# A change to a kernel

A Trainium2 kernel in Tile for eight cores. Each change is traced through the code before it is run; then its result is given, and at the end why.

## The inputs

From the reference program:

~~~python
kernel_name = 'mk_adaln_d1_jaxref_r4_e2a5cf'
~~~

The reference program's inputs, by name, type and shape, before any split over the cores:

~~~text
L0_attn_hidden_states: bfloat16 [4, 1024, 256]
L0_attn_Wq: bfloat16 [1024, 256]
L0_attn_Wk: bfloat16 [1024, 256]
L0_attn_Wv: bfloat16 [1024, 256]
L0_attn_Wa: bfloat16 [16, 256]
L0_attn_ba: bfloat16 [16]
L0_attn_Wb: bfloat16 [16, 256]
L0_attn_bb: bfloat16 [16]
L0_attn_conv_q_w: bfloat16 [1024, 1, 4]
L0_attn_conv_q_b: bfloat16 [1024]
L0_attn_conv_k_w: bfloat16 [1024, 1, 4]
L0_attn_conv_k_b: bfloat16 [1024]
L0_attn_conv_v_w: bfloat16 [1024, 1, 4]
L0_attn_conv_v_b: bfloat16 [1024]
L0_attn_Wg: bfloat16 [1024, 256]
L0_attn_bg: bfloat16 [1024]
L0_attn_Wo: bfloat16 [256, 1024]
L0_ffn_router_w: bfloat16 [8, 256]
L0_ffn_w1: bfloat16 [8, 512, 256]
L0_ffn_b1: bfloat16 [8, 512]
L0_ffn_w2: bfloat16 [8, 256, 512]
L0_ffn_b2: bfloat16 [8, 256]
L0_c: bfloat16 [4, 256]
L0_wmod: bfloat16 [256, 1536]
~~~

## The kernel

This version passes the check below.

~~~python
from concourse import mybir
import concourse.bass as bass
from concourse.replica_groups import get_hbm_peer
BF = mybir.dt.bfloat16
F32 = mybir.dt.float32
I32 = mybir.dt.int32
ACT = mybir.ActivationFunctionType
ALU = mybir.AluOpType
AX = mybir.AxisListType
def input_shard_spec():
    ab = ("core_a", "core_b")
    return {
        "L0_attn_hidden_states": (ab, None, None),
        "L0_attn_Wq": ("hbm", None),
        "L0_attn_Wk": ("hbm", None),
        "L0_attn_Wv": ("hbm", None),
        "L0_attn_Wg": ("hbm", None),
        "L0_attn_Wa": ("hbm", None),
        "L0_attn_Wb": ("hbm", None),
        "L0_attn_ba": ("hbm",),
        "L0_attn_bb": ("hbm",),
        "L0_attn_conv_q_w": ("hbm", None, None),
        "L0_attn_conv_k_w": ("hbm", None, None),
        "L0_attn_conv_v_w": ("hbm", None, None),
        "L0_attn_conv_q_b": ("hbm",),
        "L0_attn_conv_k_b": ("hbm",),
        "L0_attn_conv_v_b": ("hbm",),
        "L0_attn_bg": ("hbm",),
        "L0_attn_Wo": (None, "hbm"),
        "L0_c": (ab, None),
    }
CLIP = 5.0
THR = 5.0
XDVE = False
def kernel(tc, ins, outs):
    nc = tc.nc
    V, S, G, T = nc.vector, nc.scalar, nc.gpsimd, nc.tensor
    pid = nc.partition_id()
    x_in = ins["L0_attn_hidden_states"]
    NC_, NP, CH = 16, 4, 64
    U = NC_ * NP
    import contextlib
    es = contextlib.ExitStack()
    cst = es.enter_context(tc.sbuf_pool(name="cst", bufs=1))
    big = es.enter_context(tc.sbuf_pool(name="big", bufs=1))
    wk = es.enter_context(tc.sbuf_pool(name="wk", bufs=2))
    ps = es.enter_context(tc.psum_pool(name="ps", bufs=1))
    def psum(shape, dt=F32, tag="pt"):
        t = ps.tile([128, 512], F32, name=tag, tag=tag, bufs={"pt": 5, "pi": 3}[tag])
        n = 1
        for s in shape[1:]:
            n *= s
        v = t[:] if dt == F32 else t[:].bitcast(dt)
        v = v[:, 0:n]
        if len(shape) == 3:
            v = v.rearrange("p (a b) -> p a b", a=shape[1])
        elif len(shape) == 4:
            v = v.rearrange("p (a b c) -> p a b c", a=shape[1], b=shape[2])
        return v
    def q3(n):
        return ins[f"L0_attn_{n}"].rearrange("(a p) -> a p", p=128)
    crow = cst.tile([2, 128], BF, name="crow")
    nc.scalar.dma_start(out=crow[:], in_=ins["L0_c"][0].rearrange("(a p) -> a p", p=128))
    xt = big.tile([128, 8, 256], BF, name="xt", tag="xt")
    nc.sync.dma_start(out=xt[:, 0:4], in_=x_in[0, 0:512].rearrange("(a p) d -> p a d", p=128))
    wmod = big.tile([128, 2, 1536], BF, name="wmod", tag="sA")
    wmv = ins["L0_wmod"].rearrange("(a p) n -> p a n", p=128)
    nc.sync.dma_start(out=wmod[:, :, 0:512], in_=wmv[:, :, 0:512])
    WT_ = {}
    def load_w(n):
        WT_[n] = big.tile([128, 2, 512], BF, name=f"W{n}T", tag=f"W{n}T")
        nc.sync.dma_start_transpose(out=WT_[n][:], in_=ins[f"L0_attn_W{n}"][:, :])
    load_w("k")
    wab = cst.tile([16, 256], BF, name="wab")
    nc.scalar.dma_start(out=wab[0:8, :], in_=ins["L0_attn_Wa"][:, :])
    nc.scalar.dma_start(out=wab[8:16, :], in_=ins["L0_attn_Wb"][:, :])
    nc.sync.dma_start(out=xt[:, 4:8], in_=x_in[0, 512:1024].rearrange("(a p) d -> p a d", p=128))
    cw = {}
    for n in "kqv":
        cw[n] = cst.tile([128, 4, 4], BF, name=f"cw{n}")
    def load_cw(n):
        nc.sync.dma_start(out=cw[n][:], in_=ins[f"L0_attn_conv_{n}_w"].rearrange("(a p) o k -> p a (o k)", p=128))
    load_cw("k")
    brow = cst.tile([16, 128], BF, name="brow")
    for i, n in ((1, "conv_k_b"), (0, "conv_q_b"), (2, "conv_v_b"), (3, "bg")):
        nc.sync.dma_start(out=brow[4 * i:4 * i + 4, :], in_=q3(n))
    abb = cst.tile([1, 16], BF, name="abb")
    nc.sync.dma_start(out=abb[:, 0:8], in_=ins["L0_attn_ba"].rearrange("(o a) -> o a", o=1))
    nc.sync.dma_start(out=abb[:, 8:16], in_=ins["L0_attn_bb"].rearrange("(o a) -> o a", o=1))
    load_w("q")
    load_cw("q")
    load_w("v")
    load_cw("v")
    nc.sync.dma_start(out=wmod[:, :, 512:1536], in_=wmv[:, :, 512:1536])
    load_w("g")
    rwn = cst.tile([8, 256], BF, name="rwn")
    nc.sync.dma_start(out=rwn[:], in_=ins["L0_ffn_router_w"][:, :])
    b1n = cst.tile([32, 128], BF, name="b1n")
    nc.sync.dma_start(out=b1n[:], in_=ins["L0_ffn_b1"].rearrange("e (a p) -> (e a) p", p=128))
    b2n = cst.tile([8, 256], BF, name="b2n")
    nc.sync.dma_start(out=b2n[:], in_=ins["L0_ffn_b2"][:, :])
    hfi = pid % 2
    xo = []
    for h in range(2):
        xo.append(big.tile([128, 2, 256], BF, name=f"xo{h}"))
        nc.sync.dma_start(out=xo[h][:], in_=x_in[0, bass.ds(hfi * 256 + h * 512, 256), :].rearrange("(a p) d -> p a d", p=128))
    WoT = big.tile([128, 4, 256], BF, name="WoT")
    nc.sync.dma_start_transpose(out=WoT[:], in_=ins["L0_attn_Wo"][:, :])
    w1T = big.tile([128, 8, 2, 512], BF, name="w1T")
    w2a = big.tile([128, 4, 4, 256], BF, name="w2a")
    for e in range(8):
        nc.sync.dma_start_transpose(out=w1T[:, e], in_=ins["L0_ffn_w1"][e])
        if e < 4:
            nc.sync.dma_start_transpose(out=w2a[:, e], in_=ins["L0_ffn_w2"][e])
    w2T = [w2a, None]
    ident = cst.tile([128, 128], BF, name="ident")
    V.memset(ident[:], 0.0)
    G.affine_select(out=ident[:], in_=ident[:], compare_op=ALU.not_equal, fill=1.0, base=0,
                    pattern=[[-1, 128]], channel_multiplier=1)
    identf = cst.tile([128, 128], F32, name="identf")
    V.tensor_copy(identf[:], ident[:])
    id2 = cst.tile([128, 64], BF, name="id2")
    V.tensor_tensor(id2[:], ident[:, 0:64], ident[:, 64:128], op=ALU.add)
    ones = cst.tile([128, 64], BF, name="ones")
    V.memset(ones[:], 1.0)
    zer = cst.tile([128, 64], F32, name="zer")
    V.memset(zer[:], 0.0)
    epsc = cst.tile([128, 1], F32, name="epsc")
    V.memset(epsc[:], 1e-5)
    stmp = cst.tile([128, 32], BF, name="stmp")
    G.memset(stmp[:], 1.0)
    G.affine_select(out=stmp[:], in_=stmp[:], compare_op=ALU.is_ge, fill=0.0, base=0,
                    pattern=[[-4, 32]], channel_multiplier=1)
    G.affine_select(out=stmp[:], in_=stmp[:], compare_op=ALU.is_ge, fill=0.0, base=3,
                    pattern=[[4, 32]], channel_multiplier=-1)
    selc = cst.tile([128, 16], BF, name="selc")
    G.tensor_tensor(selc[:], stmp[:, 0:16], stmp[:, 16:32], op=ALU.add)
    dm = cst.tile([128, 4], F32, name="dm")
    V.tensor_reduce(dm[:], identf[:].rearrange("p (k a) -> p a k", a=4), axis=AX.X, op=ALU.add)
    e63 = cst.tile([128, 2, 64], F32, name="e63")
    V.tensor_copy(e63[:, 0], identf[:, 63:64].to_broadcast([128, 64]))
    V.tensor_copy(e63[:, 1], identf[:, 127:128].to_broadcast([128, 64]))
    def transp(dst, src, rows, cols):
        p = psum([128, rows], BF)
        T.transpose(p[0:cols, 0:rows], src, ident[0:rows, 0:rows])
        V.tensor_copy(dst, p[0:cols, 0:rows])
    cT = cst.tile([128, 2], BF, name="cT")
    csil = cst.tile([2, 128], BF, name="csil")
    S.activation(csil[:], crow[:], ACT.Silu)
    p = psum([128, 2], BF)
    T.transpose(p[:, 0:2], csil[:], ident[0:2, 0:2])
    S.copy(cT[:], p[:, 0:2])
    modc = cst.tile([128, 8], F32, name="modc")
    def mod_cols(i0, whichs):
        mp = psum([128, 4])
        for w_i, which in enumerate(whichs):
            for dt_ in range(2):
                col = which * 256 + dt_ * 128
                for kt in range(2):
                    T.matmul(mp[:, w_i * 2 + dt_:w_i * 2 + dt_ + 1], wmod[:, kt, col:col + 128], cT[:, kt:kt + 1],
                             start=(kt == 0), stop=(kt == 1))
        V.tensor_copy(modc[:, i0:i0 + 4], mp)
        V.tensor_scalar(modc[:, i0 + 2:i0 + 4], modc[:, i0 + 2:i0 + 4], 1.0, None, ALU.add)
    mod_cols(0, [0, 1])
    def layernorm_g(src, nt, dstT, off, sh_i, sc_i):
        mv = wk.tile([128, 8, 2], F32, name="mv")
        for t in range(nt):
            b6 = wk.tile([128, 6], F32, name="b6")
            V.bn_stats(b6[:], src[:, t])
            V.bn_aggr(mv[:, t], b6[:])
        rs = wk.tile([128, 8], F32, name="rs")
        S.activation(rs[:, 0:nt], mv[:, 0:nt, 1], ACT.Sqrt, bias=epsc[:])
        V.reciprocal(rs[:, 0:nt], rs[:, 0:nt])
        h0s = []
        for t in range(nt):
            h0 = wk.tile([128, 256], BF, name="h0", bufs=4)
            V.tensor_scalar(h0[:], src[:, t], mv[:, t, 0:1], rs[:, t:t + 1], ALU.subtract, ALU.mult)
            h0s.append(h0)
        yield
        for t in range(nt):
            h0 = h0s[t]
            p = psum([128, 2, 128], BF)
            for kt in range(2):
                T.transpose(p[:, kt], h0[:, kt * 128:(kt + 1) * 128], ident[:])
            for kt in range(2):
                dst = dstT[:, kt, off + t * 128:off + (t + 1) * 128]
                if kt == 0:
                    S.activation(dst, p[:, kt], ACT.Identity,
                                 bias=modc[:, sh_i + kt:sh_i + kt + 1], scale=modc[:, sc_i + kt:sc_i + kt + 1])
                else:
                    V.tensor_scalar(dst, p[:, kt], modc[:, sc_i + kt:sc_i + kt + 1], modc[:, sh_i + kt:sh_i + kt + 1],
                                    ALU.mult, ALU.add)
    def layernorm_T(*a):
        for _ in layernorm_g(*a):
            pass
    hT = big.tile([128, 2, 1024], BF, name="hT", tag="hT")
    layernorm_T(xt[:, 0:4], 4, hT, 0, 0, 2)
    bcol = cst.tile([128, 16], F32, name="bcol")
    transp(bcol[:], brow[:], 16, 128)
    wabT = cst.tile([128, 2, 2, 2, 4], BF, name="wabT")
    for kt in range(2):
        p = psum([128, 16], BF)
        T.transpose(p[:, 0:16], wab[:, kt * 128:(kt + 1) * 128], ident[0:16, 0:16])
        V.tensor_copy(wabT[:, kt].rearrange("p r a q -> p a q r"), p[:, 0:16].rearrange("p (a q r) -> p a q r", a=2, r=2))
    abbp = cst.tile([1, 2, 2, 4], BF, name="abbp")
    V.tensor_copy(abbp[:].rearrange("p r a q -> p a q r"), abb[:].rearrange("p (a q r) -> p a q r", a=2, r=2))
    KQ = [big.tile([128, 4, 2, 512], BF, name=f"KQ_{h}", tag=f"KQ{h}") for h in range(2)]
    vT = [big.tile([128, 4, 512], BF, name=f"vT_{h}", tag=f"vT{h}") for h in range(2)]
    gT = big.tile([128, 4, 1024], BF, name="gT")
    uT = {}
    for n, tg in (("k", "NG1"), ("q", "BP1"), ("v", "MQ1")):
        uT[n] = big.tile([128, 4, 1028], BF, name=f"u{n}", tag=tg)
        V.memset(uT[n][:, :, 0:3], 0.0)
    dst_of = {"k": lambda ct, hf: KQ[hf][:, ct, 0], "q": lambda ct, hf: KQ[hf][:, ct, 1], "v": lambda ct, hf: vT[hf][:, ct]}
    bi_of = {"q": 0, "k": 1, "v": 2}
    nev = [0]
    def proj_u(n, ct, hf):
        p = psum([128, 512])
        for kt in range(2):
            T.matmul(p, WT_[n][:, kt, ct * 128:(ct + 1) * 128], hT[:, kt, hf * 512:(hf + 1) * 512],
                     start=(kt == 0), stop=(kt == 1))
        d = uT[n][:, ct, 3 + hf * 512:3 + (hf + 1) * 512]
        if hf == 1 or (n == "k" and ct % 2 == 1):
            S.copy(d, p)
        else:
            V.tensor_copy(d, p)
    def make_dg(n):
        dgs = []
        dga = big.tile([128, 4, 4, 128], BF, name=f"dg{n}", tag={"k": "X", "v": "UW", "q": "Y"}[n])
        for ct in range(4):
            dg = dga[:, ct]
            G.tensor_tensor(dg, ident[:].unsqueeze(1).to_broadcast([128, 4, 128]),
                            cw[n][:, ct].unsqueeze(2).to_broadcast([128, 4, 128]), op=ALU.mult)
            dgs.append(dg)
        return dgs
    def conv(n, dgs, ct, hf):
        p = psum([128, 512])
        for j in range(4):
            T.matmul(p, dgs[ct][:, j], uT[n][:, ct, hf * 512 + j:hf * 512 + j + 512], start=(j == 0), stop=(j == 3))
        bi = bi_of[n]
        S.activation(dst_of[n](ct, hf), p, ACT.Silu, bias=bcol[:, bi * 4 + ct:bi * 4 + ct + 1])
    def project(n, hfs, dgs):
        tiles = [(ct, hf) for hf in hfs for ct in range(4)]
        proj_u(n, *tiles[0])
        for i in range(len(tiles)):
            if i + 1 < len(tiles):
                proj_u(n, *tiles[i + 1])
            conv(n, dgs, *tiles[i])
            yield
    def run(g, n=None):
        for i, _ in enumerate(g):
            if n is not None and i + 1 >= n:
                return
    def weave(main, fill, per):
        acc = 0.0
        for _ in main:
            acc += per
            while acc >= 1.0:
                acc -= 1.0
                next(fill, None)
    def chain(*gs):
        for g in gs:
            yield from g
    def project_g(hf):
        for ct in range(4):
            p = psum([128, 512])
            for kt in range(2):
                T.matmul(p, WT_["g"][:, kt, ct * 128:(ct + 1) * 128], hT[:, kt, hf * 512:(hf + 1) * 512],
                         start=(kt == 0), stop=(kt == 1))
            S.activation(gT[:, ct, hf * 512:(hf + 1) * 512], p, ACT.Silu, bias=bcol[:, 12 + ct:13 + ct])
            yield
    dgk = make_dg("k")
    run(project("k", [0], dgk))
    layernorm_T(xt[:, 4:8], 4, hT, 512, 0, 2)
    zp = psum([128, 16, 8])
    for r in range(2):
        for c in range(16):
            for kt in range(2):
                T.matmul(zp[r * 64:(r + 1) * 64, c], hT[:, kt, c * 64:(c + 1) * 64], wabT[:, kt, r].rearrange("p a q -> p (a q)"),
                         start=(kt == 0), stop=(kt == 1))
    zb = psum([128, 8])
    for r in range(2):
        T.matmul(zb[r * 64:(r + 1) * 64], ones[0:1, 0:64], abbp[:, r].rearrange("p a q -> p (a q)"), start=True, stop=True)
    zbs = cst.tile([128, 8], F32, name="zbs")
    V.tensor_copy(zbs[:], zb)
    zs = cst.tile([128, 16, 8], F32, name="zs")
    V.tensor_tensor(zs[:], zp, zbs[:].unsqueeze(1).to_broadcast([128, 16, 8]), op=ALU.add)
    ab = cst.tile([128, 16, 2, 4], F32, name="ab")
    S.activation(ab[:], zs[:].rearrange("p c (a q) -> p c a q", a=2), ACT.Sigmoid)
    al2 = cst.tile([128, 2, 16, 4], F32, name="al2")
    aT = cst.tile([128, 2, 64], F32, name="aT")
    aH = cst.tile([128, 2, 64], BF, name="aH")
    Yx = cst.tile([128, 2, 4, 64], BF, name="Yx")
    GT = cst.tile([64, 2, 64], F32, name="GT")
    YG = cst.tile([64, 2, 4, 64], BF, name="YG")
    Gam = cst.tile([128, 64], F32, name="Gam")
    nGam = cst.tile([128, 64], BF, name="nGam")
    gcb = cst.tile([128, 64], F32, name="gcb")
    def alpha_chain():
        V.tensor_copy(al2[:], ab[:, :, 0].unsqueeze(1).to_broadcast([128, 2, 16, 4]))
        yield
        p = psum([128, 128])
        T.transpose(p, al2[:].rearrange("p a c q -> p (a c q)"), identf[:])
        V.tensor_copy(aT[:].rearrange("p a b -> p (a b)"), p)
        V.tensor_copy(aH[:], aT[:])
        V.tensor_tensor(aH[64:128], aT[64:128], aH[64:128], op=ALU.subtract)
        V.memset(aH[:, :, 0:1], 0.0)
        for r in range(2):
            V.tensor_tensor_scan(GT[:, r], aT[0:64, r], zer[0:64], 1.0, ALU.mult, ALU.add)
        yield
        p = psum([128, 64])
        T.transpose(p, GT[:].rearrange("p a b -> p (a b)"), identf[0:64, 0:64])
        V.tensor_copy(Gam[:], p)
        V.tensor_scalar(nGam[:], Gam[:], -1.0, None, ALU.mult)
        yield
        p = psum([128, 64])
        T.matmul(p, e63[:].rearrange("p a b -> p (a b)"), Gam[:], start=True, stop=True)
        V.tensor_copy(gcb[:], p)
        for r in range(2):
            V.tensor_tensor(Yx[:, r], aH[:, r].unsqueeze(1).to_broadcast([128, 4, 64]),
                            dm[:].unsqueeze(2).to_broadcast([128, 4, 64]), op=ALU.mult)
            V.tensor_tensor(YG[:, r], GT[:, r].unsqueeze(1).to_broadcast([64, 4, 64]),
                            dm[0:64].unsqueeze(2).to_broadcast([64, 4, 64]), op=ALU.mult)
        yield
    nrm = cst.tile([128, 64], F32, name="nrm")
    rw = cst.tile([128, 64], F32, name="rw")
    def norms(h):
        n2 = psum([128, 64])
        for ct in range(4):
            ksq = wk.tile([128, 512], BF, name="ksq", tag="kr")
            kk = KQ[h][:, ct, 0]
            G.tensor_tensor(ksq[:], kk, kk, op=ALU.mult)
            for c in range(8):
                for r in range(2):
                    T.matmul(n2[r * 64:(r + 1) * 64, c * 4 + ct:c * 4 + ct + 1],
                             ksq[r * 64:(r + 1) * 64, c * 64:(c + 1) * 64], ones[r * 64:(r + 1) * 64, 0:1],
                             start=True, stop=True)
            yield
        us = slice(h * 32, (h + 1) * 32)
        S.activation(nrm[:, us], n2[:, 0:32], ACT.Sqrt)
        V.tensor_scalar(nrm[:, us], nrm[:, us], 1e-12, None, ALU.max)
        V.reciprocal(rw[:, us], nrm[:, us])
        V.tensor_tensor(rw[:, us], rw[:, us], rw[:, us], op=ALU.mult)
        rv = rw[:, us].rearrange("p (c q) -> p c q", q=4)
        V.tensor_tensor(rv, rv, ab[:, h * 8:(h + 1) * 8, 1], op=ALU.mult)
    zm = {}
    LV = [2, 4, 8, 16, 32]
    mtmp = cst.tile([128, 64], BF, name="mtmp")
    for m in LV:
        mtmp = wk.tile([128, 64], BF, name="mtmp")
        G.memset(mtmp[:], -1.0)
        nb = 64 // m
        v = mtmp[:].rearrange("p (b c) -> p b c", c=m)
        G.affine_select(out=v, in_=v, compare_op=ALU.is_ge, fill=0.0, base=-m,
                        pattern=[[-2 * m, nb], [0, m]], channel_multiplier=1)
        G.affine_select(out=v, in_=v, compare_op=ALU.is_ge, fill=0.0, base=2 * m - 1,
                        pattern=[[2 * m, nb], [0, m]], channel_multiplier=-1)
        z = cst.tile([128, 32], BF, name=f"zm{m}")
        G.tensor_tensor(z[:], mtmp[:, 0:32], mtmp[:, 32:64], op=ALU.add)
        zm[m] = z
    ym = cst.tile([128, 64], BF, name="ym")
    ymt = wk.tile([128, 2, 32, 2], BF, name="ymt")
    G.memset(ymt[:], 0.0)
    yv = ymt[:].rearrange("p a b e -> p (a b) e")
    G.affine_select(out=yv[:, :, 1], in_=yv[:, :, 1], compare_op=ALU.not_equal, fill=-1.0, base=0,
                    pattern=[[-2, 64]], channel_multiplier=1)
    G.tensor_tensor(ym[:].rearrange("p (b e) -> p b e", e=2), ymt[:, 0], ymt[:, 1], op=ALU.add)
    BP, NG, MQ, Dh, AB = ([None, None] for _ in range(5))
    kap = cst.tile([128, 64], F32, name="kap")
    kqd = [nc.dram_tensor(f"kqd{h}", [128, 4, 2, 512], BF) for h in range(2)]
    def gram(h):
        BP[h] = big.tile([128, 32, 3, 64], BF, name=f"BP_{h}", tag=f"BP{h}")
        NG[h] = big.tile([128, 32, 2, 64], BF, name=f"NG_{h}", tag=f"NG{h}")
        MQ[h] = big.tile([128, 32, 2, 64], BF, name=f"MQ_{h}", tag=f"MQ{h}")
        Dh[h] = big.tile([128, 32, 64], BF, name=f"D_{h}", tag=("xt", "vT0")[h])
        AB[h] = big.tile([128, 32, 2, 64], BF, name=f"AB_{h}", tag=("AB0", "KQ0")[h])
        nc.sync.dma_start(out=kqd[h][:, :, :, :], in_=KQ[h][:])
        for cc in range(4):
            c2 = h * 4 + cc
            ul = slice(cc * 8, cc * 8 + 8)
            ug = slice(c2 * 8, c2 * 8 + 8)
            p = psum([128, 2, 256])
            pg = psum([128, 2, 256])
            for k in range(2):
                c = 2 * c2 + k
                for r in range(2):
                    T.matmul(p[r * 64:(r + 1) * 64, k], selc[:, c:c + 1].to_broadcast([128, 64]), Yx[:, r].rearrange("p a b -> p (a b)"),
                             start=True, stop=True)
                    T.matmul(pg[r * 64:(r + 1) * 64, k], selc[0:64, c:c + 1].to_broadcast([64, 64]), YG[:, r].rearrange("p a b -> p (a b)"),
                             start=True, stop=True)
            dw = wk.tile([128, 8, 64], BF, name="dw")
            G.tensor_tensor(dw[:], id2[:].unsqueeze(1).to_broadcast([128, 8, 64]),
                            rw[:, ug].unsqueeze(2).to_broadcast([128, 8, 64]), op=ALU.mult)
            G.tensor_tensor(MQ[h][:, ul, 1], id2[:].unsqueeze(1).to_broadcast([128, 8, 64]),
                            gcb[:, ug].unsqueeze(2).to_broadcast([128, 8, 64]), op=ALU.mult)
            D = Dh[h][:, ul]
            V.tensor_tensor_scan(D.rearrange("p a b -> p (a b)"), p.rearrange("p a b -> p (a b)"),
                                 dw[:].rearrange("p a b -> p (a b)"), 0.0, ALU.mult, ALU.add)
            for k in range(2):
                c = 2 * c2 + k
                cx = slice((cc * 2 + k) * 64, (cc * 2 + k + 1) * 64)
                g = psum([128, 4, 2, 64])
                for q in range(4):
                    for r in range(2):
                        R = slice(r * 64, (r + 1) * 64)
                        T.matmul(g[R, q], KQ[h][R, q, 0, cx], KQ[h][R, q, :, cx],
                                 start=True, stop=True)
                V.tensor_tensor(BP[h][:, cc * 8 + k * 4:cc * 8 + k * 4 + 4, 0:2], g,
                                D[:, k * 4:(k + 1) * 4].unsqueeze(2).to_broadcast([128, 4, 2, 64]), op=ALU.mult)
            for k in range(2):
                c = 2 * c2 + k
                V.tensor_tensor(MQ[h][:, cc * 8 + k * 4:cc * 8 + k * 4 + 4, 0], KQ[h][:, :, 1, (cc * 2 + k) * 64:(cc * 2 + k + 1) * 64],
                                pg[:, k].rearrange("p (q t) -> p q t", q=4), op=ALU.mult)
            pk = psum([128, 8, 64], BF)
            pv = psum([128, 8, 64], BF)
            for k in range(2):
                cx = slice((cc * 2 + k) * 64, (cc * 2 + k + 1) * 64)
                for q in range(4):
                    for r in range(2):
                        R = slice(r * 64, (r + 1) * 64)
                        T.transpose(pk[R, k * 4 + q], KQ[h][R, q, 0, cx], ident[R, R])
                        T.transpose(pv[R, k * 4 + q], vT[h][R, q, cx], ident[R, R])
            kr = wk.tile([128, 8, 64], BF, name="kr")
            S.copy(kr[:], pk)
            S.activation(AB[h][:, ul, 1], pk, ACT.Abs)
            V.tensor_reduce(kap[:, ug], AB[h][:, ul, 1], axis=AX.X, op=ALU.max)
            V.tensor_tensor(BP[h][:, ul, 2], pk, D[:, :, 63:64].to_broadcast([128, 8, 64]), op=ALU.mult)
            G.tensor_tensor(NG[h][:, ul, 1], kr[:], nGam[:, ug].unsqueeze(2).to_broadcast([128, 8, 64]), op=ALU.mult)
            V.tensor_tensor(NG[h][:, ul, 0], pv, nrm[:, ug].unsqueeze(2).to_broadcast([128, 8, 64]), op=ALU.mult)
            yield
    ZB = {}
    Ys_ = [None, None]
    def halves(t, hh, m):
        return t.rearrange("p u (b h c) -> p u b h c", h=2, c=m)[:, :, :, hh]
    def inverse(h):
        X = big.tile([128, 32, 64], BF, name="X", tag="X")
        Y = big.tile([128, 32, 64], BF, name="Y", tag="Y")
        for gi in range(4):
            us = slice(gi * 8, gi * 8 + 8)
            G.tensor_tensor(Y[:, us], BP[h][:, us, 0], ym[:].unsqueeze(1).to_broadcast([128, 8, 64]), op=ALU.mult)
            V.tensor_tensor(Y[:, us], Y[:, us], id2[:].unsqueeze(1).to_broadcast([128, 8, 64]), op=ALU.add)
        for gi in range(2):
            p = psum([128, 16, 64], BF, tag="pi")
            for u in range(16):
                for r in range(2):
                    R = slice(r * 64, (r + 1) * 64)
                    T.transpose(p[R, u], Y[R, gi * 16 + u], ident[R, R])
            S.copy(X[:, gi * 16:gi * 16 + 16], p)
        def zstep(m, gi):
            us = slice(gi * 16, (gi + 1) * 16)
            Xf = halves(X[:, us], 0, m)
            ZB[m, gi] = big.tile([128, 16, 64], BF, name="ZB", tag="ZB", bufs=4)
            G.memset(halves(ZB[m, gi][:], 1, m), 0.0)
            z = psum([128, 16, 32], tag="pi")
            for u in range(16):
                for r in range(2):
                    R = slice(r * 64, (r + 1) * 64)
                    T.matmul(z[R, u].rearrange("p (b c) -> p b c", c=m), BP[h][R, gi * 16 + u, 0], Xf[R, u],
                             start=True, stop=True)
            Zf = halves(ZB[m, gi][:], 0, m)
            if m == 32:
                V.tensor_tensor(Zf[:, :, 0], z, zm[m][:].unsqueeze(1).to_broadcast([128, 16, 32]), op=ALU.mult)
            else:
                V.tensor_tensor(Zf, z.rearrange("p u (b c) -> p u b c", c=m),
                                zm[m][:].rearrange("p (b c) -> p b c", c=m).unsqueeze(1).to_broadcast([128, 16, 32 // m, m]),
                                op=ALU.mult)
        def upd(m, gi):
            us = slice(gi * 16, (gi + 1) * 16)
            Xf, Ys, Zf = halves(X[:, us], 0, m), halves(Y[:, us], 1, m), halves(ZB[m, gi][:], 0, m)
            px = None
            if m < 32:
                px = psum([128, 16, 32], tag="pi")
                pm = px.rearrange("p u (b c) -> p u b c", c=m)
                for r in range(2):
                    R = slice(r * 64, (r + 1) * 64)
                    T.matmul(px[R].rearrange("p u (b c) -> p (u b) c", c=m), ident[R, R],
                             X[R, us].rearrange("p u (b h c) -> p (u b) h c", h=2, c=m)[:, :, 0],
                             start=True, stop=False, skip_group_check=True)
                for u in range(16):
                    for r in range(2):
                        R = slice(r * 64, (r + 1) * 64)
                        T.matmul(pm[R, u], Y[R, gi * 16 + u], Zf[R, u], start=False, stop=(u == 15), skip_group_check=True)
                if XDVE:
                    V.tensor_copy(Xf, pm)
                else:
                    S.copy(Xf, pm)
            py = psum([128, 16, 32], tag="pi")
            pm = py.rearrange("p u (b c) -> p u b c", c=m)
            for r in range(2):
                R = slice(r * 64, (r + 1) * 64)
                for uu in range(1):
                    T.matmul(py[R].rearrange("p u (b c) -> p (u b) c", c=m), ident[R, R],
                             Y[R, us].rearrange("p u (b h c) -> p (u b) h c", h=2, c=m)[:, :, 1],
                             start=True, stop=False, skip_group_check=True)
            for u in range(16):
                for r in range(2):
                    R = slice(r * 64, (r + 1) * 64)
                    T.matmul(pm[R, u], ZB[m, gi][R, u], Ys[R, u], start=False, stop=(u == 15), skip_group_check=True)
            S.copy(Ys, pm)
        Ys_[h] = Y
        yield
        zstep(2, 0)
        yield
        for m in LV:
            zstep(m, 1)
            yield
            upd(m, 0)
            yield
            if m < 32:
                zstep(m * 2, 0)
                yield
            upd(m, 1)
            yield
    Sst_ = [None]
    yg = [None, None]
    UWs = [None, None]
    WTs = [None, None]
    def mats(h, Y):
        WTs[h] = big.tile([128, 32, 64], BF, name="WTt", tag=("hT", "X")[h])
        UW = big.tile([128, 32, 2, 64], BF, name="UW", tag="UW")
        UWs[h] = UW
        for gi in range(8):
            p = psum([128, 4, 2, 64])
            for u in range(4):
                for r in range(2):
                    R = slice(r * 64, (r + 1) * 64)
                    T.matmul(p[R, u], Y[R, gi * 4 + u], NG[h][R, gi * 4 + u], start=True, stop=True)
            S.copy(UW[:, gi * 4:gi * 4 + 4], p)
        for gi in range(8):
            p = psum([128, 4, 2, 64])
            for u in range(4):
                for r in range(2):
                    R = slice(r * 64, (r + 1) * 64)
                    T.matmul(p[R, u], UW[R, gi * 4 + u, 1], BP[h][R, gi * 4 + u, 1:3], start=True, stop=True)
            mq = MQ[h][:, gi * 4:gi * 4 + 4]
            V.tensor_tensor(mq, mq, p, op=ALU.add)
    def mats_b(h, Y):
        for gi in range(4):
            p = psum([128, 8, 64])
            for u in range(8):
                for r in range(2):
                    R = slice(r * 64, (r + 1) * 64)
                    T.matmul(p[R, u], NG[h][R, gi * 8 + u, 1], Y[R, gi * 8 + u], start=True, stop=True)
            S.copy(WTs[h][:, gi * 8:gi * 8 + 8], p)
    def scan(h):
        UW = UWs[h]
        Sst = Sst_[0]
        for cl in range(8):
            c = h * 8 + cl
            sp = psum([128, 4, 64])
            for q in range(4):
                for r in range(2):
                    R = slice(r * 64, (r + 1) * 64)
                    u = cl * 4 + q
                    T.matmul(sp[R, q], BP[h][R, u, 2], UW[R, u, 0], start=(q == 0), stop=False, skip_group_check=True)
            for q in range(4):
                for r in range(2):
                    R = slice(r * 64, (r + 1) * 64)
                    u = cl * 4 + q
                    T.matmul(sp[R, q], MQ[h][R, u, 1], Sst[R, c, q], start=False, stop=(q == 3), skip_group_check=True)
            S.copy(Sst[:, c + 1], sp)
            if cl % 2 == 0:
                op = psum([128, 4, 2, 64])
            for q in range(4):
                for r in range(2):
                    R = slice(r * 64, (r + 1) * 64)
                    u = cl * 4 + q
                    T.matmul(op[R, q, cl % 2], Sst[R, c, q], MQ[h][R, u, 0], start=True, stop=False, skip_group_check=True)
                    T.matmul(op[R, q, cl % 2], UW[R, u, 0], BP[h][R, u, 1], start=False, stop=True, skip_group_check=True)
            if cl % 2 == 1:
                ts = slice((c - 1) * 64, (c + 1) * 64)
                tl = slice((cl - 1) * 64, (cl + 1) * 64)
                V.tensor_tensor(yg[h][:, :, tl], op.rearrange("p q k t -> p q (k t)"), gT[:, :, ts], op=ALU.mult)
                bound_up(h, cl // 2)
                if cl > 1:
                    bound_main(h, cl // 2 - 1)
            yield
    onesf = cst.tile([128, 64], F32, name="onesf")
    V.memset(onesf[:], 1.0)
    flags = [None, None]
    bst = [None, None]
    def bound_up(h, cc):
        UW, Sst = UWs[h], Sst_[0]
        if cc == 0:
            bst[h] = (wk.tile([128, 32, 2], F32, name="rc", bufs=1), wk.tile([128, 32], F32, name="smx", bufs=1))
        ul = slice(cc * 8, cc * 8 + 8)
        up = psum([128, 8, 64])
        for r in range(2):
            R = slice(r * 64, (r + 1) * 64)
            T.matmul(up[R], ident[R, R], UW[R, ul, 0], start=True, stop=False, skip_group_check=True)
        for k in range(8):
            for r in range(2):
                R = slice(r * 64, (r + 1) * 64)
                T.matmul(up[R, k], WTs[h][R, cc * 8 + k], Sst[R, h * 8 + cc * 2 + k // 4, k % 4], start=False, stop=(k == 7),
                         skip_group_check=True)
        ua = wk.tile([128, 8, 64], BF, name="ua", tag="kr")
        S.activation(ua[:], up, ACT.Abs)
        mu = wk.tile([128, 8], F32, name="mu")
        V.tensor_reduce(mu[:], ua[:], axis=AX.X, op=ALU.max)
        G.tensor_tensor(AB[h][:, ul, 0], ua[:], kap[:, h * 32 + cc * 8:h * 32 + cc * 8 + 8].unsqueeze(2).to_broadcast([128, 8, 64]),
                        op=ALU.mult)
        G.tensor_tensor(AB[h][:, ul, 1], AB[h][:, ul, 1], mu[:].unsqueeze(2).to_broadcast([128, 8, 64]), op=ALU.mult)
        V.tensor_reduce(bst[h][1][:, ul], Sst[:, h * 8 + cc * 2:h * 8 + cc * 2 + 2].rearrange("p c q i -> p (c q) i"),
                        axis=AX.X, op=ALU.max, apply_absolute_value=True)
    def bound_main(h, cc):
        rc = bst[h][0]
        for j in range(2):
            pb = psum([128, 4, 2, 64])
            for k in range(4):
                u = cc * 8 + j * 4 + k
                for r in range(2):
                    R = slice(r * 64, (r + 1) * 64)
                    T.matmul(pb[R, k], Dh[h][R, u], AB[h][R, u], start=True, stop=True)
            V.tensor_reduce(rc[:, cc * 8 + j * 4:cc * 8 + j * 4 + 4], pb, axis=AX.X, op=ALU.max)
    def bound_end(h):
        us = slice(h * 32, h * 32 + 32)
        rc, sm = bst[h]
        p = psum([128, 128])
        T.transpose(p[0:32], sm[:], identf[:])
        s2 = wk.tile([32, 2], F32, name="s2", bufs=1)
        V.tensor_reduce(s2[:], p[0:32].rearrange("p (r j) -> p r j", r=2), axis=AX.X, op=ALU.max)
        p = psum([128, 32])
        for r in range(2):
            T.matmul(p[r * 64:(r + 1) * 64], s2[:, r:r + 1].to_broadcast([32, 64]), identf[0:32, 0:32], start=True, stop=True)
        tb = wk.tile([128, 32], F32, name="tb", bufs=1)
        V.tensor_tensor(tb[:], p, Gam[:, us], op=ALU.mult)
        V.tensor_tensor(sm[:], rc[:, :, 0], rc[:, :, 1], op=ALU.min)
        V.tensor_tensor(tb[:], tb[:], sm[:], op=ALU.add)
        V.tensor_scalar(tb[:], tb[:], THR, 0.5, ALU.is_le, ALU.is_lt)
        bad = wk.tile([128, 8], F32, name="bad", bufs=1)
        V.tensor_reduce(bad[:], tb[:].rearrange("p (c q) -> p c q", q=4), axis=AX.X, op=ALU.add)
        p = psum([128, 8])
        T.matmul(p[0:1], onesf[:, 0:1], bad[:], start=True, stop=True)
        fl = cst.tile([1, 9], F32, name=f"fl{h}")
        V.tensor_copy(fl[:, 0:8], p[0:1])
        V.tensor_reduce(fl[:, 8:9], p[0:1], axis=AX.X, op=ALU.add)
        fli = cst.tile([1, 1], I32, name=f"fli{h}")
        V.tensor_copy(fli[:], fl[:, 8:9])
        flags[h] = (fl, fli)
    def guard(h):
        fl, fli = flags[h]
        Sst = Sst_[0]
        fv = nc.values_load(fli[0:1, 0:1], min_val=0, max_val=65536, skip_runtime_bounds_check_because="a count")
        with tc.If(fv > 0):
            if h == 0:
                s4 = big.tile([128, 2, 2, 4, 64], F32, name="s4", tag="hT")
                sc = [s4[:, 0], s4[:, 1]] + [big.tile([128, 2, 4, 64], F32, name=f"sc{i}", tag=i)[:] for i in ("WqT", "WvT")]
            else:
                sc = [big.tile([128, 2, 4, 64], F32, name=f"sc{i}", tag="ZB", bufs=4)[:] for i in range(4)]
            pA = psum([128, 2, 4, 64])
            pB = psum([128, 4, 64])
            pu, pv = pA[:, 0], pA[:, 1]
            po = pB[:, :, 0]
            sd = big.tile([128, 2, 4, 64], F32, name="sd", tag="att")
            S32, K32 = sc[0][:, 0], sc[0][:, 1]
            Q32, Abc = sc[1][:, 0], sc[1][:, 1]
            Wk, m1 = sc[2][:, 0], sc[2][:, 1]
            z, zmx = sc[3][:, 0], sc[3][:, 1]
            yo, wv = sd[:, 0], sd[:, 1]
            kqt = big.tile([128, 12, 64], BF, name="kqc", tag="WgT")
            kqc = kqt[:, 0:8].rearrange("p (q k) t -> p q k t", k=2)
            dirty = cst.tile([128, 1], F32, name=f"dirty{h}")
            run = cst.tile([1, 1], F32, name=f"run{h}")
            runi = cst.tile([1, 1], I32, name=f"runi{h}")
            V.memset(dirty[:], 0.0)
            with tc.For_i(0, 8) as cl:
                c = cl + h * 8
                V.tensor_tensor(run[:], fl[:, bass.ds(cl, 1)], dirty[0:1], op=ALU.add)
                V.tensor_copy(runi[:], run[:])
                rv = nc.values_load(runi[0:1, 0:1], min_val=0, max_val=65536, skip_runtime_bounds_check_because="a count")
                with tc.If(rv > 0):
                    nc.sync.dma_start(out=kqt[:, 0:8], in_=kqd[h][:, :, :, bass.ds(cl * 64, 64)].rearrange("p q k t -> p (q k) t"))
                    V.tensor_copy(kqt[:, 8:12], NG[h][:, bass.ds(cl * 4, 4), 0])
                    V.tensor_copy(K32, kqc[:, :, 0])
                    V.tensor_copy(Q32, kqc[:, :, 1])
                    V.tensor_copy(S32.unsqueeze(1), Sst[:, bass.ds(c, 1)])
                    V.memset(zmx, 0.0)
                    for src, dst in ((ab[:, bass.ds(c, 1), 0], Abc), (rw[:, bass.ds(c * 4, 4)], Wk)):
                        ac = wv[:, 0, 0:4]
                        V.tensor_copy(ac if dst is Wk else ac.unsqueeze(1), src)
                        V.tensor_tensor(m1, id2[:].unsqueeze(1).to_broadcast([128, 4, 64]),
                                        ac.unsqueeze(2).to_broadcast([128, 4, 64]), op=ALU.mult)
                        p = pB
                        for r in range(2):
                            R = slice(r * 64, (r + 1) * 64)
                            T.matmul(p[R], onesf[R], m1[R], start=True, stop=True)
                        V.tensor_copy(dst, p)
                    V.tensor_tensor(Wk, Wk, K32, op=ALU.mult)
                    with tc.For_i(0, 64) as t:
                        ic = wk.tile([128, 1], BF, name="ic")
                        V.tensor_copy(ic[:], id2[:, bass.ds(t, 1)])
                        kc, qc = wv[:, 0, 0:4], wv[:, 0, 4:8]
                        V.tensor_copy(kc.unsqueeze(2), K32[:, :, bass.ds(t, 1)])
                        V.tensor_copy(qc.unsqueeze(2), Q32[:, :, bass.ds(t, 1)])
                        for r in range(2):
                            R = slice(r * 64, (r + 1) * 64)
                            T.matmul(pv[R], ic[R].to_broadcast([64, 64]), kqt[R, 8:12],
                                     start=True, stop=True)
                            for q in range(4):
                                T.matmul(pu[R, q], kc[R, q:q + 1].to_broadcast([64, 64]), S32[R, q],
                                         start=True, stop=True)
                        V.tensor_tensor(m1, pu, Abc[:, :, bass.ds(t, 1)].to_broadcast([128, 4, 64]), op=ALU.mult)
                        V.tensor_tensor(m1, pv, m1, op=ALU.subtract)
                        V.tensor_tensor(m1, m1, Wk[:, :, bass.ds(t, 1)].to_broadcast([128, 4, 64]), op=ALU.mult)
                        V.tensor_tensor(z, S32, Abc[:, :, bass.ds(t, 1)].to_broadcast([128, 4, 64]), op=ALU.mult)
                        V.tensor_tensor(z, z, m1, op=ALU.add)
                        V.tensor_scalar(S32, z, CLIP, -CLIP, ALU.min, ALU.max)
                        V.tensor_tensor(z, z, z, op=ALU.mult)
                        V.tensor_tensor(zmx, zmx, z, op=ALU.max)
                        for r in range(2):
                            R = slice(r * 64, (r + 1) * 64)
                            for q in range(4):
                                T.matmul(po[R, q:q + 1], S32[R, q], qc[R, q:q + 1], start=True, stop=True)
                        V.tensor_copy(yo[:, :, bass.ds(t, 1)], po.unsqueeze(2))
                    V.tensor_copy(Sst[:, bass.ds(c + 1, 1)], S32.unsqueeze(1))
                    V.tensor_tensor(yg[h][:, :, bass.ds(cl * 64, 64)], yo, gT[:, :, bass.ds(c * 64, 64)], op=ALU.mult)
                    V.tensor_scalar(zmx, zmx, CLIP * CLIP, None, ALU.is_gt)
                    zr = wv[:, 0, 0:1]
                    V.tensor_reduce(zr, zmx.rearrange("p q i -> p (q i)"), axis=AX.X, op=ALU.add)
                    p = pB[:, 0, 0:1]
                    T.matmul(p[0:1], onesf[:, 0:1], zr, start=True, stop=True)
                    V.tensor_tensor(dirty[0:1], dirty[0:1], p[0:1], op=ALU.add)
    hx = pid % 2
    atts, rcv, obs = [None] * 2, [None] * 2, [None] * 2
    def attn_out(h):
        att = big.tile([128, 4, 256], BF, name=f"att{h}", tag="att")
        atts[h] = att
        rcv[h] = big.tile([128, 2, 256], BF, name=f"rcv{h}", tag="WkT")
        with tc.collective(replica_groups=[list(range(8))], shared_outs=[rcv[h][:]], sems=1, alternate_barrier_sems=True) as cc:
            for t in range(4):
                p = psum([128, 256])
                for q in range(4):
                    T.matmul(p, yg[h][:, q, t * 128:(t + 1) * 128], WoT[:, q], start=(q == 0), stop=(q == 3))
                V.tensor_tensor(att[:, t], p, gate[:, 0], op=ALU.mult)
            for arm in tc.SwitchCoreId([mybir.EngineType.Pool], n=128):
                par = arm.logical & 1
                peer = get_hbm_peer(arm.pa)
                cc.remote_dma(rcv[h][:], att[:, 2 - 2 * par:4 - 2 * par], remote_sem=cc.sems[0], pid=peer.peer_pid,
                              routing_id=peer.peer_routing_id, dma_engine_mask=peer.peer_dma_mask)
            cc.wait_inc(cc.sems[0], 16, acquire=[rcv[h][:]])
        V.tensor_tensor(xo[h][:], xo[h][:], att[:, bass.ds(hx * 2, 2)], op=ALU.add)
    sts = [None, None]
    def moe_a(h):
        x1 = big.tile([128, 2, 256], F32, name="x1", tag=("WqT", "WgT")[h])
        V.tensor_tensor(x1[:], xo[h][:], rcv[h][:], op=ALU.add)
        if h == 0:
            h2T = big.tile([128, 2, 256], BF, name="h2T", tag="WvT")
        else:
            h2T = big.tile([128, 2, 256], BF, name="h2T", tag="ZB", bufs=4)
        for _ in layernorm_g(x1, 2, h2T, 0, 4, 6):
            yield
        yield
        lp = psum([128, 2, 8])
        for t in range(2):
            for kt in range(2):
                T.matmul(lp[:, t], h2T[:, kt, t * 128:(t + 1) * 128], rwT[:, kt], start=(kt == 0), stop=(kt == 1))
        lg = wk.tile([128, 2, 8], F32, name="lg")
        V.tensor_copy(lg[:], lp)
        m8 = wk.tile([128, 2, 8], F32, name="m8")
        for t in range(2):
            V.max(m8[:, t], lg[:, t])
        msk = wk.tile([128, 2, 8], F32, name="msk")
        V.tensor_tensor(msk[:], lg[:], m8[:, :, 1:2].to_broadcast([128, 2, 8]), op=ALU.is_ge)
        V.tensor_tensor(lg[:], lg[:], m8[:, :, 0:1].to_broadcast([128, 2, 8]), op=ALU.subtract)
        S.activation(lg[:], lg[:], ACT.Exp)
        V.tensor_tensor(lg[:], lg[:], msk[:], op=ALU.mult)
        sm = wk.tile([128, 2], F32, name="sm")
        V.tensor_reduce(sm[:], lg[:], axis=AX.X, op=ALU.add)
        V.reciprocal(sm[:], sm[:])
        cmb = wk.tile([128, 2, 8], BF, name="cmb")
        V.tensor_tensor(cmb[:], lg[:], sm[:].unsqueeze(2).to_broadcast([128, 2, 8]), op=ALU.mult)
        st = dict(h=h, x1=x1, h2T=h2T, mids={})
        sts[h] = st
        moe_w1(st, 0)
        yield
        moe_w1(st, 1)
        combT = wk.tile([8, 256], BF, name="combT")
        p = psum([128, 2, 128], BF)
        for t in range(2):
            T.transpose(p[0:8, t], cmb[:, t], ident[:])
        V.tensor_copy(combT[:], p[0:8].rearrange("p a b -> p (a b)"))
        cbc = big.tile([128, 8, 256], BF, name="cbc", tag=("hT", "Y")[h])
        st["cbc"], st["combT"] = cbc, combT
        cb_pair(st, 0)
        fo = st["fo"] = [psum([128, 256], tag=("pt", "pi")[h]) for _ in range(2)]
        for t in range(2):
            T.matmul(fo[t], combT[:, t * 128:(t + 1) * 128], b2n[:], start=True, stop=False)
        yield
    def cb_pair(st, e):
        p = psum([128, 2, 256])
        for k in range(2):
            T.matmul(p[:, k], ident[0:8, e + k:e + k + 1].to_broadcast([8, 128]), st["combT"][:], start=True, stop=True)
        V.tensor_copy(st["cbc"][:, e:e + 2], p)
    def moe_w1(st, i):
        e, fp = i // 2, i % 2
        h2T = st["h2T"]
        p = psum([128, 2, 256])
        mid = st["mids"][i] = wk.tile([128, 2, 256], BF, name="mid", bufs=4)
        for f in range(2):
            ft = fp * 2 + f
            for kt in range(2):
                T.matmul(p[:, f], w1T[:, e, kt, ft * 128:(ft + 1) * 128], h2T[:, kt], start=(kt == 0), stop=(kt == 1))
        for f in range(2):
            ft = fp * 2 + f
            S.activation(mid[:, f], p[:, f], ACT.Gelu, bias=b1c[:, e * 4 + ft:e * 4 + ft + 1])
    def moe_e(h):
        st = sts[h]
        cbc, fo = st["cbc"], st["fo"]
        for i in range(16):
            e, fp = i // 2, i % 2
            mid = st["mids"].pop(i)
            V.tensor_tensor(mid[:], mid[:], cbc[:, e].unsqueeze(1).to_broadcast([128, 2, 256]), op=ALU.mult)
            if i + 2 < 16:
                moe_w1(st, i + 2)
            if e % 2 == 0 and e < 6 and fp == 1:
                cb_pair(st, e + 2)
            for f in range(2):
                ft = fp * 2 + f
                for t in range(2):
                    T.matmul(fo[t], mid[:, f, t * 128:(t + 1) * 128], w2T[e // 4][:, e % 4, ft], start=False,
                             stop=(e == 7 and ft == 3))
            yield
    def moe_b(h):
        st = sts[h]
        x1, fo = st["x1"], st["fo"]
        ob = big.tile([128, 2, 256], BF, name=f"ob{h}")
        for t in range(2):
            tmp = wk.tile([128, 256], F32, name="ftmp")
            V.tensor_tensor(tmp[:], fo[t], gate[:, 1], op=ALU.mult)
            V.tensor_tensor(ob[:, t], tmp[:], x1[:, t], op=ALU.add)
        obs[h] = ob
    def gather(h):
        ev = big.tile([128, 8, 2, 256], BF, name=f"ev{h}", tag=("NG0", "MQ0")[h])
        with tc.collective(replica_groups=[list(range(8))], shared_outs=[ev[:]], sems=1, alternate_barrier_sems=True) as cc:
            n = cc.remote_dma_broadcast_einops(ev[:], obs[h][:], remote_sem=cc.sems[0], repeat="R p a d -> S p R a d")
            cc.wait_inc(cc.sems[0], n, acquire=[ev[:]])
        o = outs[0].rearrange("b (h f a p) d -> h b p f a d", h=2, f=2, a=2)
        for b in range(4):
            eng = nc.sync if h == 0 or b % 2 == 0 else nc.scalar
            eng.dma_start(out=o[h, b], in_=ev[:, 2 * b:2 * b + 2])
    dgq = make_dg("q")
    pq0 = project("q", [0], dgq)
    al = alpha_chain()
    next(al)
    weave(pq0, al, 1.0)
    run(al)
    dgv = make_dg("v")
    pv0 = project("v", [0], dgv)
    run(pv0, 1)
    weave(norms(0), pv0, 1.0)
    run(pv0)
    weave(gram(0), chain(project("k", [1], dgk), project("q", [1], dgq), project("v", [1], dgv)), 3.0)
    run(norms(1))
    def gr1g():
        pg = chain(project_g(0), project_g(1))
        for _ in gram(1):
            yield
            next(pg, None)
            yield
            next(pg, None)
            yield
        yield from pg
    fl0 = gr1g()
    weave(inverse(0), fl0, 0.6)
    run(fl0)
    mats(0, Ys_[0])
    mats_b(0, Ys_[0])
    mod_cols(4, [3, 4])
    b1c = cst.tile([128, 32], F32, name="b1c")
    transp(b1c[:], b1n[:], 32, 128)
    rwT = cst.tile([128, 2, 8], BF, name="rwT")
    for kt in range(2):
        transp(rwT[:, kt], rwn[:, kt * 128:(kt + 1) * 128], 8, 128)
    gate = cst.tile([128, 2, 256], F32, name="gate")
    for i, which in enumerate([2, 5]):
        p = psum([128, 256])
        for kt in range(2):
            T.matmul(p, cT[:, kt:kt + 1].to_broadcast([128, 128]), wmod[:, kt, which * 256:(which + 1) * 256],
                     start=(kt == 0), stop=(kt == 1))
        sg = wk.tile([128, 256], F32, name="sg", tag="ftmp")
        V.tensor_scalar(sg[:], p, 0.0, 2.0, ALU.is_ge, ALU.mult)
        V.tensor_scalar(sg[:], sg[:], -1.0, None, ALU.add)
        S.activation(gate[:, i], p, ACT.Abs)
        V.tensor_scalar(gate[:, i], gate[:, i], 0.25, None, ALU.max)
        V.tensor_tensor(gate[:, i], gate[:, i], sg[:], op=ALU.mult)
    Sst = big.tile([128, 17, 4, 64], BF, name="Sst", tag="sA")
    Sst_[0] = Sst
    V.memset(Sst[:, 0], 0.0)
    yg[0] = big.tile([128, 4, 512], BF, name="yg0", tag="vT1")
    inv1 = inverse(1)
    weave(scan(0), inv1, 1.0)
    bound_main(0, 3)
    bound_end(0)
    w2T[1] = big.tile([128, 4, 4, 256], BF, name="w2b", tag="KQ1")
    for e in range(4, 8):
        nc.sync.dma_start_transpose(out=w2T[1][:, e - 4], in_=ins["L0_ffn_w2"][e])
    run(inv1, 5)
    guard(0)
    attn_out(0)
    run(inv1, 3)
    weave(moe_a(0), inv1, 1.0)
    m0 = moe_e(0)
    weave(inv1, m0, 1.0)
    yg[1] = big.tile([128, 4, 512], BF, name="yg1", tag="xt")
    mats(1, Ys_[1])
    mats_b(1, Ys_[1])
    weave(scan(1), m0, 0.5)
    bound_main(1, 3)
    bound_end(1)
    run(m0, 2)
    guard(1)
    attn_out(1)
    run(m0, 4)
    weave(moe_a(1), m0, 1.0)
    run(m0)
    moe_b(0)
    m1 = moe_e(1)
    run(m1, 2)
    gather(0)
    run(m1)
    moe_b(1)
    gather(1)
    es.close()
~~~

## The check

Each version is built for the chip and then run in the instruction-level simulator with its race detector on. The run must end, and the outputs must be finite and agree with the reference within bounds. A version can fail by a data race, a semaphore race, a deadlock, NaN or inf, wrong values, a read of memory that it has not written, or a refusal by the build. The simulator fills memory that was never written with NaN and refuses most reads of bytes that still belong to an earlier tile. Tile gives a tile its slot at its first write; tiles of one tag take their slots in the order in which the code first writes them, while other ready work may be reordered; a deadlock over slots is found when the kernel is built. The race detector takes semaphore waits and drains, with what follows from them, as order. Queue order serves between TensorE's matmuls and transposes, except in the row-tile case below; on another engine it does not order a compute instruction's write after an earlier compute instruction's read, whatever the distance. It also counts as data races, when nothing orders them, two engines on one PSUM bank and 32-partition quadrant, reads included; two matmuls from different row tiles of one tiling mode into one bank and quadrant; and two Pool instructions in which different Q7 cores both read or both write the same 16 partitions, the cores being counted from each operand's start partition. A wait on an engine's compute instruction covers its earlier compute instructions. Most reads of SBUF or PSUM bytes last written under another tensor's name are refused, padding included.

## Change 1, to the kernel above

~~~diff
--- before.py
+++ after.py
@@ -271,7 +271,11 @@
             yield
     dgk = make_dg("k")
     run(project("k", [0], dgk))
+    dgq = make_dg("q")
+    pq0 = project("q", [0], dgq)
+    run(pq0, 1)
     layernorm_T(xt[:, 4:8], 4, hT, 512, 0, 2)
+    run(pq0, 1)
     zp = psum([128, 16, 8])
     for r in range(2):
         for c in range(16):
@@ -838,17 +842,14 @@
         for b in range(4):
             eng = nc.sync if h == 0 or b % 2 == 0 else nc.scalar
             eng.dma_start(out=o[h, b], in_=ev[:, 2 * b:2 * b + 2])
-    dgq = make_dg("q")
-    pq0 = project("q", [0], dgq)
+    dgv = make_dg("v")
+    pv0 = project("v", [0], dgv)
     al = alpha_chain()
     next(al)
-    weave(pq0, al, 1.0)
-    run(al)
-    dgv = make_dg("v")
-    pv0 = project("v", [0], dgv)
-    run(pv0, 1)
-    weave(norms(0), pv0, 1.0)
-    run(pv0)
+    qv0 = chain(pq0, pv0)
+    weave(norms(0), qv0, 1.0)
+    weave(al, qv0, 1.0)
+    run(qv0)
     weave(gram(0), chain(project("k", [1], dgk), project("q", [1], dgq), project("v", [1], dgv)), 3.0)
     run(norms(1))
     def gr1g():
~~~

### Trace

1. The diff, hunk by hunk.
   - Hunk 1 adds `dgq = make_dg("q")`, `pq0 = project("q", [0], dgq)` and `run(pq0, 1)` before the second `layernorm_T`, and another `run(pq0, 1)` after it. It touches tag "Y" (dgq), `uT["q"]` (tag "BP1"), `KQ[0][:, ct, 1]` and PSUM tag "pt".
   - Hunk 2 drops the old q lines and moves `make_dg("v")` (tag "UW") ahead of `al`. It builds `qv0 = chain(pq0, pv0)`, weaves `norms(0)` with `qv0`, weaves `al` with `qv0`, then runs `qv0`.

2. Are all names defined at the new place? `make_dg`, `proj_u`, `conv`, `project` and `run` stand above `dgk`. `chain` and `weave` also do. `dgq` keeps its name for the later `project("q", [1], dgq)`. The `run` inside `guard` is local. Closed.

3. Generator counts. `project("q", [0], …)` has four tiles and four yields.
   - First `run(pq0, 1)`: proj 0, proj 1, conv 0, then return at `i + 1 >= n`. `pq0` still holds the generator, so it is suspended, not closed.
   - Second run: proj 2, conv 1.
   - `norms(0)` yields four times. Fill 1 gives q proj 3 and conv 2. Fill 2 gives q conv 3. Fill 3 ends `pq0` and gives v proj 0, proj 1, conv 0. Fill 4 gives v proj 2, conv 1.
   - `al` has four yields, one spent by `next(al)`, so three remain. The fills are v proj 3 with conv 2, then v conv 3, then exhaustion, absorbed by `next(fill, None)`.
   - The loop in `weave` runs `al` to its end, and `run(qv0)` finds nothing left. All four q and four v tiles for half 0 are issued once, before `gram(0)`.

4. Do the early q steps read written bytes? `proj_u` reads `WT_["q"]` (transposing load issued earlier) and `hT[:, kt, 0:512]`, written by the first `layernorm_T`. Conv for half 0 reads `uT` columns 0 to 514: columns 0:3 come from the memset and 3:515 from `proj_u`. `dgs` is written on Pool from `ident` and `cw["q"]`; `bcol` precedes. The second layernorm writes columns 512:1024 of `hT`, disjoint from these reads. Every read has its writer ahead of it.

5. Slots of the single-buffer tags. On "Y", `dgq` is still the first tile, ahead of `inverse`'s Y. On "UW", `dgv` remains ahead of `mats`. `uT["q"]` was first written by its memset, and `BP_1` comes in `gram(1)` after q half 1. No single-buffer tag changes its first-write order and no space is added.

6. Does "pt", five slots, close a cycle? `n2` is live through `norms(0)`. Between its first matmul and its last reader stand q proj 3, conv 2, conv 3, v proj 0, proj 1, conv 0, proj 2, conv 1: eight tiles, where the old order had proj 2, conv 1, proj 3, conv 2, conv 3: five. Were slots strictly rotated, the fifth tile, v proj 1, would want `n2`'s slot. Releasing `n2` needs the remaining `ksq` squares (tag "kr", two slots, freed by the matmuls), their matmuls and the Sqrt read. None of those needs a later "pt" tile, so they can proceed ahead. With a free pool, one slot is held and each project tile frees after one evacuation. No cycle appears.

7. Does `norms(0)` need anything now issued later? It reads `KQ[0][:, ct, 0]`, finished by project k, and `ab[:, 0:8, 1]`, finished before. Concurrently conv q writes `KQ[0][:, ct, 1]`, the other 512-element row of each ct, so bytes are disjoint between Pool and ScalarE.

8. Does anything read alpha outputs early? Outside `alpha_chain`, `nGam`, `gcb`, `Yx` and `YG` are first read in `gram(0)`, `Gam` in `bound_end`. All of `al` precedes them, and its operands are unaltered.

9. PSUM banks and row tiles. The Trainium skill's PSUM page forbids two engines on one bank and quadrant. `n2` keeps a tile of its own, and its r = 0 and r = 1 row tiles write partitions 0:64 and 64:128, different quadrants. A bank's next user follows the evacuation by VectorE or ScalarE, which itself waits on the last matmul. Accumulation of each conv stays in its own tile, so another tile's `start=True` clears no bits there.

10. Weighing. The change reorders independent work, with all data written before its readers. The riskiest new access is conv q writing `KQ[0][:, ct, 1]` beside the `ksq` reads; `kk = KQ[h][:, ct, 0]` keeps them apart. The longer life of `n2` closes by step 6. The forecast is a pass.

Verdict before the run: it passes the check (chance of passing: 91 in 100).

### Result

The version passed the check.

## Why change 1 passed

A near version produced NaN or inf:

~~~text
concourse.bass_interp.WorkerFailure: Worker process crashed during simulation: 1 (exit code 1), 2 (exit code 1), 3 (exit code 1), 4 (exit code 1), 5 (exit code 1), 6 (exit code 1), 7 (exit code 1), 8 (exit code 1)
Worker 1 raised bass_rust.NonfiniteError: pt_715 has 32768 nan elements, 50%
(The other workers' errors are in this exception's `raised`, and on stderr.)
~~~

From that version to this one:

~~~diff
--- before.py
+++ after.py
@@ -847,7 +847,8 @@
     al = alpha_chain()
     next(al)
-    weave(norms(0), chain(pq0, pv0), 1.0)
-    weave(al, pv0, 1.0)
-    run(pv0)
+    qv0 = chain(pq0, pv0)
+    weave(norms(0), qv0, 1.0)
+    weave(al, qv0, 1.0)
+    run(qv0)
     weave(gram(0), chain(project("k", [1], dgk), project("q", [1], dgq), project("v", [1], dgv)), 3.0)
     run(norms(1))
~~~

The easiest place to break was the lifetime of the generators, not a buffer. `chain` delegates with `yield from`, and `weave` stops asking for filler as soon as its main generator ends. After four fills beside `norms(0)`, `pv0` has done only v conv 0 and conv 1. The line `qv0 = chain(pq0, pv0)` keeps the chain under a name, so it stays suspended, and `weave(al, qv0, 1.0)` issues v conv 2 and conv 3.

The near version passed `chain(pq0, pv0)` as an unnamed argument. When that `weave` returned, nothing held the chain. Python closes such a generator, and closing one suspended in `yield from` also closes the inner `pv0`. Its `weave(al, pv0, 1.0)` and `run(pv0)` then issued nothing of `pv0`. `vT[0]` kept ct 2 and 3 unwritten, and `gram(0)` transposes `vT[h][R, q, cx]` for all four q into `pv`.

Two of four q is half of 128 × 512 = 65536 elements, which is the message's `32768 nan elements, 50%`. The message prints only `pt_715`, so `pv` is the likely tile. The closing rule is Python's and not printed above; the NaN fill is in the check's text. The moved q tiles are safe: half 0 reads `hT` columns 0:512, while the second layernorm writes 512:1024.

The trace in hindsight. Step 3 decided it: its recount shows all four q and four v half-0 tiles issued before `gram(0)`. The eight "pt" tiles between `n2`'s first matmul and its last reader, against five before, recount correctly.

Step 3 noted that `pq0` "still holds the generator, so it is suspended, not closed", but did not ask the same of the chain, where the name `qv0` is what matters and where the near version broke. Step 6 rested partly on an assumption about how slots are handed out. The result settles that this build finds no slot deadlock and that the detector reports no race; it settles nothing about the chip.

To carry over. When a change weaves a `chain` of generators across several calls, check that one name holds the chain until it is drained, since dropping it closes the suspended inner generator and silently skips its remaining tiles.
